# A change to a kernel

A Trainium2 kernel in raw Bass. Each change is traced through the code before it is run; then its result is given, and at the end why.

## The inputs

From the reference program:

~~~python
kernel_name = 'mk_prb_d1_jaxref_r8_9cd6d6'
~~~

The reference program's inputs, by name, type and shape:

~~~text
L0_attn_x: float32 [32, 256, 128]
L0_attn_W_x: float32 [256, 128]
L0_attn_b_x: float32 [256]
L0_attn_W_g: float32 [256, 128]
L0_attn_b_g: float32 [256]
L0_attn_conv_w: float32 [256, 1, 3]
L0_attn_conv_b: float32 [256]
L0_attn_A_raw: float32 [256, 16]
L0_attn_B_ssm: float32 [256, 16]
L0_attn_C_ssm: float32 [256, 16]
L0_attn_W_dt: float32 [256, 128]
L0_attn_b_dt: float32 [256]
L0_attn_W_out: float32 [128, 256]
L0_attn_b_out: float32 [128]
L0_attn_ln_g: float32 [128]
L0_attn_ln_b: float32 [128]
L0_ffn_W1: float32 [8, 128, 512]
L0_ffn_b1: float32 [8, 512]
L0_ffn_W2: float32 [8, 512, 128]
L0_ffn_b2: float32 [8, 128]
~~~

## The kernel

This version passes the check below. Parts that the changes do not touch are left out, as marked.

~~~python
from contextlib import ExitStack
import concourse.bass as bass
from concourse import mybir
ALU = mybir.AluOpType
ACT = mybir.ActivationFunctionType
AX_X = mybir.AxisListType.X
F32 = mybir.dt.float32
F32R = mybir.dt.float32r
BF16 = mybir.dt.bfloat16
I32 = mybir.dt.int32
U32 = mybir.dt.uint32
P = 128
Q = 32
NQ = P // Q
FT = 256
# ... lines 16 to 19 left out
def ssm_moe_layer(nc, x, W_x, b_x, W_g, b_g, conv_w, conv_b, A_raw, B_ssm, C_ssm, W_dt, b_dt,
                  W_out, b_out, ln_g, ln_b, W1, b1, W2, b2, out):
    B, L, D = x.shape
    H, S = A_raw.shape
    E, _, DFF = W1.shape
    assert D == P and H % P == 0 and DFF % P == 0 and L % P == 0
    NTOK = B * L
    NT = NTOK // P
    HB = H // P
    KB = DFF // P
    NC = L // Q
    BC = B * NC
    CH = 512
    NCH = NTOK // CH
    TPC = CH // P
    NG = P // NQ
    NPAIR = HB * NG // 2
# ... lines 37 to 42 stand in the diff
    XT8 = NT // 8
    GB = 4
    NGATE = B // GB
    FH = FT // P
# ... lines 47 to 50 left out
    with ExitStack() as ctx:
        def sb(name, shape, dt=F32):
# ... lines 53 to 67 stand in the diff
        READ = RB[:, 1, NGRP * NQ * S:NGRP * NQ * S + NPAIR * P].rearrange("p (r m) -> p r m", m=P)
        RR = sb("RR", [P, 7 * CH], F32R)
# ... lines 70 to 72 left out
        need = sb("need", [P, 1], I32)
        needr = sb("needr", [1, MAXT + 3], I32)
        xh = [RR[:, s * CH:(s + 1) * CH] for s in range(2)]
        xl = [RR[:, (2 + s) * CH:(3 + s) * CH] for s in range(2)]
        PW = RR[:, 4 * CH:4 * CH + 2 * 3 * HB * P].rearrange("p (v j m) -> p v j m", v=2, m=P)
        W1h = [RR[:, o * DFF:(o + 1) * DFF] for o in (0, 1, 4)]
        W1l = [RR[:, o * DFF:(o + 1) * DFF] for o in (2, 3, 5)]
        XT = sb("XT", [P, 2 * FT], F32R)
        XTF = sb("XTF", [P, 2 * FT])
        NTT = MAXT + 3
        TEXP = 25
        assert TEXP < NTOK // FT
        AR = sb("AR", [P, 11 * CH])
        ZERO = AR[:, 0:2 * CH]
        mb = [AR[:, (2 + s) * CH:(3 + s) * CH] for s in range(2)]
        eb = [AR[:, (4 + s) * CH:(5 + s) * CH] for s in range(2)]
        junk = AR[:, 6 * CH:7 * CH]
        W2S = [AR[:, s * DFF:(s + 1) * DFF].rearrange("p (k d) -> p k d", k=KB) for s in range(3)]
        RAWX = sb("RAWX", [P, DFF])
        W1RAW = [AR[:, 3 * CH:4 * CH], AR[:, 9 * CH:10 * CH], AR[:, 10 * CH:11 * CH], RAWX[:, :]]
        def raw_slot(k):
            return k + 1 if k < 2 else 0 if k % 2 == 0 else 3
        def raw_loads(k):
# ... lines 96 to 105 stand in the diff
        cw = sb("cw", [P, HB, 3])
        cwn = sb("cwn", [P, HB, 3])
        cbn = sb("cbn", [P, HB])
        WoT = sb("WoT", [P, HB, D])
        b2s = sb("b2s", [P, 3, D])
        b2p = sb("b2p", [P, D])
# ... lines 112 to 118 stand in the diff
        Araw = sb("Araw", [P, HB, S])
        Bssm = sb("Bssm", [P, HB, S])
# ... lines 121 to 130 left out
        mean = sb("mean", [P, NT])
        rstd = sb("rstd", [P, NT])
# ... lines 133 to 138 stand in the diff
        A32 = sb("A32", [P, NPAIR])
        AP2 = sb("AP2", [P, 2, NPAIR])
        half4 = sb("half4", [P, 2, NQ])
# ... lines 142 to 151 left out
        def carve(region, n, dt=F32):
            a = region[:, o[0]:o[0] + n]
            o[0] += n
            return a if dt == F32 else a.bitcast(dt)
        RC1 = RC[:, 1, :]
        WRAW = carve(RC1, (3 * HB + HB) * D).rearrange("p (j d) -> p j d", d=D)
        WT = carve(RC1, 3 * HB * P)
        WOP = carve(RC1, HB * P).rearrange("p (b h) -> p b h", b=HB)
        ST = carve(RC1, NT * 6).rearrange("p (t k) -> p t k", k=6)
        lt = [carve(RC1, NT) for _ in range(12)]
        xd = carve(RC1, 2 * NT).rearrange("p (t k) -> p t k", k=2)
        ti = carve(RC1, NT, I32)
        OH = carve(RC1, E * NT // 2, BF16)
        PI = carve(RC1, E * NT)
        PA = carve(RC1, E * NT)
        ONE = carve(RC1, E * NT)
# ... lines 168 to 172 left out
        e8i = carve(RC1, E, I32)
# ... lines 174 to 180 left out
        D0 = [AR[:, 0:2 * BC], RAWX[:, :]]
        SX = [AR[:, 2 * (n + 1) * BC:2 * (n + 2) * BC] for n in range(2)]
        NDUO = NPAIR // 2
        DPB = PPB // 2
        TB8 = 8
        NB8 = NT // TB8
        TC = TB8 * D
        def batch(region, k):
            return region[:, k * TC:(k + 1) * TC].rearrange("p (t d) -> p t d", d=D)
        NAR = NB8 // 2
        GA = [batch(AR[:, 3 * CH:], n) for n in range(NAR)] + [batch(RB[:, 0, NTOK // 2:], n) for n in range(NB8 - NAR)]
        TH = NTOK // 4
        VV = [batch(RB[:, 1, o4:], k) for o4 in (0, 2 * TH, TH, 3 * TH) for k in range(2)]
        assert NB8 == 8 and NG * P == NTOK // 2 and NG * NQ * S == NTOK // 4 and PPB * P == NTOK // 4
        PS = ctx.enter_context(nc.psum_tensor("PS", [P, 8, 512], F32))
        ps = [PS[:, n, :] for n in range(8)]
        XB = [batch(RC[:, 1, :], NB8 - NAR + n) for n in range(NAR)] + [batch(RB[:, 0, :], n) for n in range(NB8 - NAR)]
        def vpsum(t):
            return ps[(t // 4) % 8][:, (t % 4) * D:(t % 4 + 1) * D]
        def vv(t):
            return VV[t // TB8][:, t % TB8, :]
# ... lines 202 to 215 left out
        s_step = sem("pool_steps")
        s_step2 = sem("sync_steps")
# ... lines 218 to 227 left out
        s_wl = sem("weights_low_ready")
        s_vt = sem("vectors_transposed")
# ... lines 230 to 236 stand in the diff
        s_oh = sem("one_hot_ready")
        s_rank = sem("ranks_ready")
# ... lines 239 to 263 left out
        s_mat = sem("matrices_ready")
# ... lines 265 to 272 left out
        s_m1 = [sem(f"expert_{n}_hidden") for n in "ab"]
        s_re = [sem(f"expert_{n}_relu") for n in "ab"]
# ... lines 275 to 288 stand in the diff
        s_fy = sem("last_rstd_estimate")
        s_fr = sem("last_scales_ready")
        s_fn = sem("last_normalised")
        s_fo = sem("output_ready")
        s_out = sem("output_stored")
# ... lines 294 to 307 stand in the diff
                 (cw[:, :, :], conv_w.rearrange("(b p) o k -> p b (o k)", p=P)),
                 (Araw[:, :, :], A_raw.rearrange("(b p) s -> p b s", p=P)),
                 (Bssm[:, :, :], B_ssm.rearrange("(b p) s -> p b s", p=P)),
                 (Cssm[:, :, :], C_ssm.rearrange("(b p) s -> p b s", p=P)),
                 (lng[:, :], ln_g.rearrange("(o d) -> o d", o=1).broadcast_to([P, D])),
                 (lnb[:, :], ln_b.rearrange("(o d) -> o d", o=1).broadcast_to([P, D])),
                 (bo[:, :], b_out.rearrange("(o d) -> o d", o=1).broadcast_to([P, D]))]
# ... lines 315 to 322 stand in the diff
            eng.wait_ge(s_bnd, 1)
            return [0, *nc.values_load_multi_w_load_instructions(tsi[0:1, :], engines=(eng.engine,), min_val=1, max_val=MAXT)[1]]
# ... lines 325 to 343 stand in the diff
            sp.wait_ge(s_nra, QT)
            def store_xn(c):
                if c >= 2:
                    sp.wait_ge(s_xt[c % 2], c // 2)
                sp.dma_start(xn_v[:, c * TPC:(c + 1) * TPC, :], XN[:, c * TPC:(c + 1) * TPC, :]).then_inc(s_xnd, 16)
            def load_w1(k):
                sp.dma_start(W1RAW[raw_slot(k)], W1[k % E]).then_inc(s_w1[raw_slot(k)], 16)
            def load_w2(k):
                sp.dma_start(W2S[k % 3], W2[k % E].rearrange("(k p) d -> p k d", p=P)).then_inc(s_w2[k % 3], 16)
                sp.dma_start(b2s[:, k % 3, :], b2[k % E:k % E + 1, :].broadcast_to([P, D])).then_inc(s_w2[k % 3], 16)
            for c in range(6):
                store_xn(c)
            bounds = expert_bounds(sp)
            sp.wait_ge(s_need, 1)
            sp.dma_start(needr[:, :], need[0:MAXT + 3, 0:1], allow_slow_non_contiguous=True).then_inc(s_needr, 16)
# ... lines 359 to 361 left out
            def wait_rows(i):
                sp.wait_ge(s_ready, sp.value_load(needr[0:1, i], min_val=1, max_val=NT))
            def load_tile(t):
# ... lines 365 to 384 stand in the diff
                sp.wait_ge(s_min[hb], NCH)
            load_w1(2)
            load_w1(3)
            load_w2(2)
            for g in range(E):
                if 1 <= g < E - 1:
                    sp.wait_ge(s_m2, bounds[g])
# ... lines 392 to 396 left out
                        sp.wait_ge(s_wps, g - 1)
                    load_w1(g + 3)
# ... lines 399 to 416 stand in the diff
            sp.sem_inc(s_step2, 1)
            sp.wait_ge(s_tt, bounds[E] + 3)
# ... lines 419 to 429 stand in the diff
                load_xn(n)
            sp.wait_ge(s_yps, NPAIR)
            for n in range(NAR, NB8):
                load_xn(n)
            for n in range(NAR, NB8):
                load_x(n)
            for n in range(NB8 - 1):
                sp.wait_ge(s_fo, n + 1)
                sp.dma_start(out_v[:, n * TB8:(n + 1) * TB8, :], VV[n]).then_inc(s_out, 16)
            n = NB8 - 1
            for h in (1, 0):
                sp.wait_ge(s_fo, n + 2 - h)
                t = n * TB8 + 4 * h
                sp.dma_start(out_v[:, t:t + 4, :], VV[n][:, 4 * h:4 * h + 4, :]).then_inc(s_out, 16)
# ... lines 444 to 449 stand in the diff
            nc.gpsimd.iota(jr[:, :], [[-1, Q]], base=Q - 1, channel_multiplier=0,
                           allow_small_or_imprecise_dtypes=True).then_inc(s_jv, 1)
            nc.gpsimd.memset(identity[:, :], 0.0).then_inc(s_const, 1)
# ... lines 453 to 455 left out
            nc.gpsimd.affine_select(out=identity[:, :], in_=identity[:, :], compare_op=ALU.not_equal, fill=1.0, base=0,
                                    pattern=[[-1, P]], channel_multiplier=1).then_inc(s_const, 1)
            nc.gpsimd.affine_select(out=NUL, in_=NUL, compare_op=ALU.is_gt, fill=-1.0, base=0,
                                    pattern=[[1, P]], channel_multiplier=-1).then_inc(s_const, 1)
            nc.gpsimd.affine_select(out=cmask[:, :].rearrange("p (b c) -> p b c", c=NC),
                                    in_=cmask[:, :].rearrange("p (b c) -> p b c", c=NC), compare_op=ALU.is_gt,
                                    fill=0.0, base=0, pattern=[[0, B], [1, NC]], channel_multiplier=0).then_inc(s_const, 1)
# ... lines 463 to 468 stand in the diff
                                      WRAW[:, 3 * HB + hb, :].rearrange("p (w m a) -> p a m w", w=2, a=2)).then_inc(s_wpm, 1)
            for q in range(QT):
                pool.wait_ge(s_nmr, q + 1)
                for t in range(PIECES[q], PIECES[q + 1] - NACT[q]):
                    ins = nc.gpsimd.tensor_scalar(XN[:, t, :], XN[:, t, :], mean[:, t:t + 1], rstd[:, t:t + 1],
# ... lines 474 to 479 left out
                                            PW[:, 0, :, :].rearrange("p j m -> p (j m)").bitcast(F32), ALU.subtract).then_inc(s_wl, 1)
# ... lines 481 to 486 stand in the diff
                    pool.wait_ge(s_scat[t % NSLOT], 16 * (t // NSLOT))
                    pool.sem_inc(s_ready, 1)
                if t < NT:
# ... lines 490 to 496 stand in the diff
                pool.wait_ge(s_xtr, i + 1)
                nc.gpsimd.tensor_tensor(XT[:, FT:2 * FT], XTF[:, slot(i)], XT[:, 0:FT].bitcast(F32), ALU.subtract
                                        ).then_inc(s_xlo, 1)
            bounds = expert_bounds(pool)
            for g in range(E):
# ... lines 502 to 505 left out
                                            ).then_inc(s_wps, 1)
# ... lines 507 to 513 stand in the diff
                pool.wait_ge(s_b2, 3 * g + 2)
                pool.wait_ge(s_small, 16 * NSMALL)
# ... lines 516 to 546 stand in the diff
            nc.scalar.preload_act_table_set("natural_log_exp_and_others")
            act.dma_start(WRAW[:, 0:HB, :], W_dt.rearrange("(b p) d -> p b d", p=P)).then_inc(s_wraw, 16)
# ... lines 549 to 551 left out
            def quarter(q):
# ... lines 553 to 556 left out
                nc.scalar.activation(rstd[:, c], lt[5][:, c], ACT.Exp, scale=-0.5).then_inc(s_lny, 1)
            def high(s, i):
                act.wait_ge(s_xt[s], i + 1)
                if not isinstance(i, int) or i:
                    act.wait_ge(s_pr[2][HB - 1], i * 2 + (s - 1))
                nc.scalar.activation(xh[s], ps[s], ACT.Copy, accum_out=sumx[:, bass.ds(i * 2 + s, 1)]).then_inc(s_hi[s], 1)
            def normalise(q):
                act.wait_ge(s_nmr, q + 1)
                for t in range(PIECES[q + 1] - NACT[q], PIECES[q + 1]):
                    if t == NT - 12:
                        high(0, 0)
                        high(1, 0)
                    ins = nc.scalar.activation(XN[:, t, :], XN[:, t, :], ACT.Identity, scale=rstd[:, t:t + 1],
                                               bias=nmr[:, t:t + 1])
                ins.then_inc(s_nra, 1)
            def weights():
                act.wait_ge(s_wt, 4 * HB)
                PWH = PW[:, 0, :, :].rearrange("p j m -> p (j m)")
                for b, n in ((0, 4 * P), (1, 2 * P)):
                    w = slice(b * 4 * P, b * 4 * P + n)
                    nc.scalar.activation(WT[:, w], ps[b][:, 0:n], ACT.Copy).then_inc(s_wr, 1)
                    nc.scalar.activation(PWH[:, w], ps[b][:, 0:n], ACT.Copy).then_inc(s_wh, 1)
                nc.scalar.activation(WoT[:, :, :].rearrange("p b d -> p (b d)"), ps[3][:, 2 * P:4 * P], ACT.Copy).then_inc(s_wo, 1)
            for q in range(QT):
                quarter(q)
                if q == QT - 1:
                    act.wait_ge(s_vt, 1)
                    nc.scalar.activation(VC[:, :], ps[2][:, 0:8 + E * KB], ACT.Copy).then_inc(s_vc, 1)
# ... lines 585 to 587 left out
            def gate_input(c):
                for hb in range(HB):
                    act.wait_ge(s_pr[2][hb], c + 1)
                    nc.scalar.activation(RC[:, hb, bass.ds(c * CH, CH)], ps[6 + hb], ACT.Identity,
                                         bias=bg[:, hb:hb + 1]).then_inc(s_ge[hb], 1)
            def softplus(c, blocks=range(HB)):
                for hb in blocks:
# ... lines 595 to 597 left out
                    nc.scalar.activation(eb[hb], eb[hb], ACT.Ln, bias=1.0, accum_out=acc1[:, hb, bass.ds(c, 1)]
# ... lines 599 to 609 left out
            bounds = expert_bounds(act)
# ... lines 611 to 619 left out
            def high_weights(k):
                act.wait_ge(s_w1[raw_slot(k)], 16)
                nc.scalar.activation(W1h[k], W1RAW[raw_slot(k)], ACT.Copy).then_inc(s_wsh, 1)
            high_weights(0)
            act.wait_ge(s_tt, 1)
            nc.scalar.activation(XT[:, 0:FT], XTF[:, 0:FT], ACT.Copy).then_inc(s_xtr, 1)
# ... lines 626 to 632 left out
            RCF = RC[:, :, :].rearrange("p b t -> p (b t)")
            def gate_piece(n):
                z = RCF[:, bass.ds(n * (GB * L), GB * L)]
                nc.scalar.activation(z, z, ACT.Tanh, scale=0.5).then_inc(s_sig, 1)
            def place_tile(i):
                act.wait_ge(s_tt, i + 1)
                act.wait_ge(s_xlo, i)
                nc.scalar.activation(XT[:, 0:FT], XTF[:, slot(i)], ACT.Copy).then_inc(s_xtr, 1)
# ... lines 641 to 643 left out
            for g in range(E):
                if g == 2:
                    with act.If(bounds[2] < NPIECE):
                        with act.Fori(bounds[2], NPIECE) as n:
                            gate_piece(n)
                if 1 <= g < E - 1:
                    k = g + 2
                    act.wait_ge(s_m2, bounds[g])
                    act.wait_ge(s_w1[raw_slot(k)], 16 * raw_loads(k))
                    nc.scalar.activation(W1h[k % 3], W1RAW[raw_slot(k)], ACT.Copy).then_inc(s_wph, 1)
                with act.Fori(bounds[g], bounds[g + 1]) as i:
                    for n in range(2):
                        e = (g + n) % E
                        for k in range(KB):
                            if k % 2 == 0:
                                act.wait_ge(s_m1[n], i * KB + (k + 2))
                            nc.scalar.activation(HID[n][:, k, :], ps[2 * n + k // 2][:, (k % 2) * FT:(k % 2 + 1) * FT],
# ... lines 661 to 665 left out
                    with act.If(i == TEXP):
                        act.wait_ge(s_earg, 1)
# ... lines 668 to 676 stand in the diff
                    act.wait_ge(s_scan, q - 1)
                for k in range(2):
                    r = 2 * q + k
                    nc.scalar.activation(D0[q % 2][:, k * BC:(k + 1) * BC], cmask[:, :], ACT.Identity,
                                         scale=A32[:, r:r + 1]).then_inc(s_d0, 1)
            nc.scalar.preload_act_table_set("natural_log_exp_and_others")
            act.wait_ge(s_mat, 1)
            decay(0)
            decay(1)
            for r in range(NPAIR):
# ... lines 687 to 689 left out
                act.wait_ge(s_yps, r + 1)
                nc.scalar.activation(UT[hb][:, 2 * rp:2 * rp + 2, :],
                                     PS[:, 2 + 2 * (r % 3):4 + 2 * (r % 3), 0:BC], ACT.Copy).then_inc(s_yev, 1)
            def scale_groups(k):
                act.wait_ge(s_fr, k + 1)
                for g in range(CUT[k], CUT[k + 1]):
                    if g in VG:
                        continue
                    for t in range(4 * g, 4 * g + 4):
                        j = t - 4 * CUT[k]
                        ins = nc.scalar.activation(vv(t), vpsum(t), ACT.Copy, scale=fs[k % 3][3][:, j:j + 1])
                    ins.then_inc(s_fn, 1)
            for g in range(NT // 4):
                k = max(j for j in range(NF) if CUT[j] <= g)
                act.wait_ge(s_po, g + 1)
# ... lines 705 to 710 left out
                if g + 1 in CUT:
# ... lines 712 to 714 left out
                    nc.scalar.activation(f[2], f[0], ACT.Ln, scale=1.0 / D, bias=epst).then_inc(s_actl, 1)
                    act.wait_ge(s_actl, k + 1)
                    nc.scalar.activation(f[3], f[2], ACT.Exp, scale=-0.5).then_inc(s_fy, 1)
            scale_groups(NF - 1)
        @block.vector
        def _(dve):
# ... lines 721 to 742 left out
            def variance(st, m, v, t1, t2):
# ... lines 744 to 748 left out
                link(V.scalar_tensor_tensor(t1, v, 1.0 / D, t2, ALU.mult, ALU.add))
            def statistics(q):
                c = slice(PIECES[q], PIECES[q + 1])
                for t in range(PIECES[q], PIECES[q + 1]):
                    if t % XT8 == 0:
                        dve.wait_ge(s_x[t // XT8], 16)
                    ins = V.bn_stats(ST[:, t, :], XN[:, t, :])
# ... lines 756 to 765 left out
                V.scalar_tensor_tensor(lt[1][:, c], lt[3][:, c], 1.0 / D, lt[2][:, c], ALU.mult, ALU.add).then_inc(s_lnv, 1)
            def scales(q):
                c = slice(PIECES[q], PIECES[q + 1])
                link(V.tensor_tensor(xd[:, c, :], XN[:, c, 0:2], mean[:, c].rearrange("p (t o) -> p t o", o=1).broadcast_to(
# ... lines 770 to 780 left out
            link(V.tensor_tensor(xd, xd, rstd[:, :].rearrange("p (t o) -> p t o", o=1).broadcast_to([P, NT, 2]), ALU.mult))
# ... lines 782 to 784 left out
            link(V.scalar_tensor_tensor(f_, a_, ROUND, rnd.broadcast_to([P, NT]), ALU.add, ALU.subtract))
# ... lines 786 to 790 left out
            link(V.scalar_tensor_tensor(g_, g_, ROUND, rnd.broadcast_to([P, NT]), ALU.add, ALU.subtract))
            link(V.scalar_tensor_tensor(h_, g_, -float(E), f_, ALU.mult, ALU.add))
            dve.wait_ge(s_iot, 3)
            V.scalar_tensor_tensor(OH.rearrange("p (e t) -> p e t", e=E),
                                   h_.rearrange("p (o t) -> p o t", o=1).broadcast_to([P, E, NT]), float(NT),
                                   e64.rearrange("p (e o) -> p e o", o=1).broadcast_to([P, E, NT]),
                                   ALU.mult, ALU.is_equal).then_inc(s_oh, 1)
            def low(s, i):
                dve.wait_ge(s_hi[s], i + 1)
                V.tensor_tensor(xl[s], ps[s], xh[s].bitcast(F32), ALU.subtract).then_inc(s_lo[s], 1)
# ... lines 801 to 808 left out
            V.tensor_tensor(PA, ps[6], PI, ALU.add).then_inc(s_rkd, 1)
# ... lines 810 to 819 left out
            V.tensor_copy(posi[:, :], lt[10]).then_inc(s_pos, 1)
            dve.wait_ge(s_vc, 1)
            def clamp(c, hb):
# ... lines 823 to 825 left out
                V.scalar_tensor_tensor(mb[hb], ps[2 + hb], bdt[:, hb:hb + 1], softc.broadcast_to([P, CH]), ALU.add, ALU.min,
                                       accum_out=acc2[:, hb, bass.ds(c, 1)]).then_inc(s_min[hb], 1)
# ... lines 828 to 835 left out
            def tiles_to(n):
                for i in range(done[0], min(n, NTT)):
                    dve.wait_ge(s_xs, 16 * NQ * (i + 1))
# ... lines 839 to 841 left out
                    V.transpose(XTF[:, slot(i)].rearrange("p (k b) -> p k b", b=Q),
                                XSIN[:, slot(i)].rearrange("p (k a) -> p k a", a=Q)).then_inc(s_tt, 1)
# ... lines 844 to 893 left out
            bounds = expert_bounds(dve)
# ... lines 895 to 903 left out
            for hb in range(HB):
                for n in range(NGATE):
# ... lines 906 to 927 left out
                    if hb == 0 and n == 0:
                        dve.wait_ge(s_ready, NT)
# ... lines 930 to 944 left out
            link(V.tensor_scalar(dtv[:, :, 0], dtv[:, :, 0], 1.0 / NTOK, DT_MIN, ALU.mult, ALU.max))
# ... lines 946 to 953 left out
            for hb in range(HB):
                V.tensor_tensor(EX[:, hb], av[:, hb].broadcast_to([P, S, Q + 1]),
                                jv[:, :].rearrange("p (o j) -> p o j", o=1).broadcast_to([P, S, Q + 1]), ALU.mult)
                ins = V.tensor_tensor(ER[:, hb], av[:, hb].broadcast_to([P, S, Q]),
                                      jr[:, :].rearrange("p (o j) -> p o j", o=1).broadcast_to([P, S, Q]), ALU.mult)
            ins.then_inc(s_earg, 1)
            tiles_to(27)
            for n in range(3 * NTOK // 2 // CH):
                hb, c = (0, n * CH) if n < NCH // 2 else (1, n * CH - NTOK // 2)
                V.memset(RB[:, hb, c:c + CH], 0.0)
# ... lines 964 to 970 left out
            for b in range(HB):
                V.scalar_tensor_tensor(WoT[:, b, :], wmean[:, b:b + 1].broadcast_to([P, D]), -1.0 / D, WoT[:, b, :],
                                       ALU.mult, ALU.add)
            link(V.scalar_tensor_tensor(bo[:, :], wmean[:, HB:HB + 1].broadcast_to([P, D]), -1.0 / D, bo[:, :],
                                        ALU.mult, ALU.add))
            link(V.tensor_copy(bop[:, :], bo[:, :]))
            link(V.tensor_tensor(bor[:, :], bo[:, :], bop[:, :], ALU.subtract))
            V.tensor_copy(bop[Q:2 * Q, :], bor[Q:2 * Q, :])
            link(V.tensor_copy(bop[2 * Q:, :], bor[2 * Q:, :]))
            link(V.tensor_tensor(bor[2 * Q:, :], bor[2 * Q:, :], bop[2 * Q:, :], ALU.subtract))
            link(V.tensor_copy(bop[2 * Q:, :], bor[2 * Q:, :]))
            link(V.tensor_reduce(half4[:, :, :], identity[:, :].rearrange("p (q h s) -> p h q s", q=NQ, h=2), AX_X, ALU.add))
# ... lines 983 to 992 left out
            for hb in range(HB):
                ins = V.tensor_tensor(KT[:, hb], EX[:, hb, :, 0:Q].rearrange("p s j -> p j s"),
                                      sv2[:, hb, :].rearrange("p (o s) -> p o s", o=1).broadcast_to([P, Q, S]), ALU.mult)
# ... lines 996 to 1008 left out
            for q in range(NQ):
# ... lines 1010 to 1018 left out
            for hb in range(HB):
                ins = V.tensor_tensor(IE[:, hb], ER[:, hb],
                                      sv[:, hb, :].rearrange("p (s o) -> p s o", o=1).broadcast_to([P, S, Q]), ALU.mult)
            link(ins)
            link(V.transpose(TB[:, 0:HB * S * Q].rearrange("p (b g s) -> p b s g", b=HB, s=S), IE))
            INJ5 = INJ.rearrange("p (b g) (q s) -> p b g q s", b=HB, q=NQ)
            for q in range(NQ):
# ... lines 1026 to 1031 left out
            for hb in range(HB):
                for rep in range(Q // S):
                    V.tensor_tensor(RD[:, hb, 0:Q, rep * S:(rep + 1) * S],
                                    EX[:, hb, :, 1:Q + 1].rearrange("p s j -> p j s"),
                                    Cssm[:, hb, :].rearrange("p (o s) -> p o s", o=1).broadcast_to([P, Q, S]), ALU.mult)
# ... lines 1037 to 1044 left out
            for ab in range(2):
                for q in range(NQ):
# ... lines 1047 to 1056 left out
            dve.wait_ge(s_re[0], bounds[E] * KB)
            for n in range(2):
                ins = V.memset(ps[n][:, :].rearrange("p (b c) -> p b c", c=NC)[:, :, 0], 0.0)
            ins.then_inc(s_mat, 1)
            def y_piece(hb, n):
                if n == 0:
                    dve.wait_ge(s_yev, (hb + 1) * PPB)
                if hb == 0 and n >= NB8 - NAR:
                    dve.wait_ge(s_xb, n - (NB8 - NAR) + 1)
                w = BC // NYP
# ... lines 1067 to 1076 stand in the diff
                    dve.wait_ge(s_yps, 2 * q - 2)
                dve.wait_ge(s_d0, 2 * q + 2)
                dve.wait_ge(s_inj, q + 1)
                V.tensor_tensor_scan(SX[q % 2], D0[q % 2], ps[q % 2], 0.0, ALU.mult, ALU.add).then_inc(s_scan, 1)
                if q >= DPB:
                    y_piece(0, q - DPB)
                if q == 2:
                    tiles_to(NTT)
                if q in XQ:
                    add_x(XQ.index(q))
# ... lines 1087 to 1089 left out
            def scale_batch(k):
# ... lines 1091 to 1094 left out
                link(V.scalar_tensor_tensor(b_, sq, EPS * D, a, ALU.add, ALU.mult))
                link(V.scalar_tensor_tensor(a, b_, -0.5 / D, c15.broadcast_to([P, w]), ALU.mult, ALU.add))
# ... lines 1097 to 1106 left out
            def gain(n):
# ... lines 1108 to 1110 left out
                V.tensor_tensor(part, part, lng[:, :].rearrange("p (o d) -> p o d", o=1).broadcast_to([P, w, D]), ALU.mult
                                ).then_inc(s_fg, 1)
            def add_base(n):
# ... lines 1114 to 1116 left out
                V.tensor_tensor(VV[n], VV[n], GA[n], ALU.add).then_inc(s_fo, 1)
# ... lines 1118 to 1153 left out
            n = NB8 - 1
            for h in (1, 0):
                part = VV[n][:, 4 * h:4 * h + 4, :]
                if h == 1:
                    dve.wait_ge(s_fp, len(VG))
                    dve.wait_ge(s_xb, NB8)
# ... lines 1160 to 1162 left out
                V.tensor_tensor(part, part, GA[n][:, 4 * h:4 * h + 4, :], ALU.add).then_inc(s_fo, 1)
        @block.tensor
        def _(pe):
# ... lines 1166 to 1168 left out
            for n in range(4 * HB):
# ... lines 1170 to 1173 left out
                T.transpose(ps[bank][:, (n % 4) * P:(n % 4 + 1) * P], src, identity[:, :]).then_inc(s_wt, 1)
            pe.wait_ge(s_small, 16 * NSMALL)
            R = 8 + E * KB
            T.transpose(ps[2][:, 0:R], vrows[:, :], identity[0:R, 0:R]).then_inc(s_vt, 1)
            def transpose_chunk(s, i):
# ... lines 1179 to 1184 left out
                for t in range(TPC):
                    ins = T.transpose(ps[s][:, t * P:(t + 1) * P], XN[:, t0 + t, :], identity[:, :])
# ... lines 1187 to 1191 left out
            T.matmul(ps[6], NUL, OH, start=True, stop=True).then_inc(s_rank, 1)
            T.matmul(ps[7], ONEB, OH, start=True, stop=True).then_inc(s_rank, 1)
            def project(s, i, parts=range(3)):
                c = i * 2 + s
                pe.wait_ge(s_lo[s], i + 1)
                for j in parts:
                    free = (s_min, s_ue, s_ge)[j]
                    for hb in range(HB):
                        if not isinstance(c, int) or c:
# ... lines 1201 to 1213 left out
            bounds = expert_bounds(pe)
# ... lines 1215 to 1231 left out
            for g in range(E):
# ... lines 1233 to 1236 left out
                with pe.Fori(bounds[g], bounds[g + 1]) as i:
                    pe.wait_ge(s_xlo, i + 1)
                    for n in range(2):
                        slot = (g + n) % 3
# ... lines 1241 to 1244 left out
                        for k in range(KB):
# ... lines 1246 to 1249 left out
                            T.matmul(bank, W1l[slot][:, w], XT[:, 0:FT], start=False, stop=True).then_inc(s_m1[n], 1)
# ... lines 1251 to 1254 left out
                    for n in range(2):
                        slot = (g + n) % 3
                        if n == 1:
                            pe.wait_ge(s_w2[slot], 32 * ((g + 1) // 3 + 1))
                        for k in range(KB):
                            pe.wait_ge(s_re[n], i * KB + (k + 1))
# ... lines 1261 to 1264 left out
            pe.wait_ge(s_mat, 1)
# ... lines 1266 to 1282 left out
            for q in range(NDUO):
# ... lines 1284 to 1286 left out
                for k in range(2):
# ... lines 1288 to 1290 left out
                    if r == 1:
                        pe.wait_ge(s_ysb, bounds[E] + 1)
                        pe.sem_inc(s_step3, 1)
# ... lines 1294 to 1300 left out
                for k in range(2):
# ... lines 1302 to 1306 left out
                    ins.then_inc(s_yps, 1)
            def first_half(n):
                pe.wait_ge(s_ytr, n * NYP // (NT // 4) + 1)
# ... lines 1310 to 1319 left out
            def second_half(n):
                pe.wait_ge(s_ytr, NYP + n * NYP // (NT // 4) + 1)
                for t in range(4 * n, 4 * n + 4):
                    ins = T.matmul(vpsum(t), YT[1][:, t * P:(t + 1) * P], WoT[:, 1, :], start=False, stop=(t % 4 == 3))
                ins.then_inc(s_po, 1)
            first_half(0)
            first_half(1)
            pe.wait_ge(s_yev, NPAIR)
# ... lines 1328 to 1353 left out
~~~

## The check

Each version is built for the chip and then run in the instruction-level simulator with its race detector on. The run must end, and the outputs must be finite and agree with the reference within bounds. A version can fail by a data race, a semaphore race, a deadlock, NaN or inf, wrong values, a read of memory that it has not written, or a refusal by the build. The simulator fills memory that was never written with NaN and refuses most reads of bytes that still belong to an earlier tile. The race detector takes semaphore waits and drains, with what follows from them, as order. Queue order serves between TensorE's matmuls and transposes, except in the row-tile case below; on another engine it does not order a compute instruction's write after an earlier compute instruction's read, whatever the distance. It also counts as data races, when nothing orders them, two engines on one PSUM bank and 32-partition quadrant, reads included; two matmuls from different row tiles of one tiling mode into one bank and quadrant; and two Pool instructions in which different Q7 cores both read or both write the same 16 partitions, the cores being counted from each operand's start partition. A wait on an engine's compute instruction covers its earlier compute instructions. Most reads of SBUF or PSUM bytes last written under another tensor's name are refused, padding included.

## Change 1, to the kernel above

~~~diff
--- before.py
+++ after.py
@@ -37,6 +37,8 @@
     PPB = NG // 2
     MAXT = (NTOK + E * (FT - 1)) // FT
     ROWS = (MAXT + 3) * FT
+    DX = 144
+    DI = D + 1
     PIECES = [0, NT // 8, NT // 2, NT]
     QT = len(PIECES) - 1
     NACT = [6, 12, 23]
@@ -53,15 +55,17 @@
             return ctx.enter_context(nc.sbuf_tensor(name, shape, dt))
         def sem(name):
             return ctx.enter_context(nc.semaphore(name))
-        xs_dram = nc.dram_tensor("sorted_tokens", [ROWS, D], F32).ap()
-        ys_dram = nc.dram_tensor("sorted_outputs", [ROWS, D], F32).ap()
+        xs_dram = nc.dram_tensor("sorted_tokens", [ROWS, DX], F32).ap()
+        yt_dram = nc.dram_tensor("expert_outputs", [1 + NTOK, D], F32).ap()
         xn_dram = nc.dram_tensor("normalised_tokens", [NTOK, D], F32).ap()
-        RA = sb("RA", [P, NTOK])
+        RA = sb("RA", [P, (NT - 1) * DI + DX])
         RB = sb("RB", [P, HB, NTOK])
         RC = sb("RC", [P, HB, NTOK])
-        XN = RA[:, :].rearrange("p (t d) -> p t d", d=D)
-        UT = [RA[:, :].rearrange("p (g c) -> p g c", g=NG), RC[:, 0, :].rearrange("p (g c) -> p g c", g=NG)]
-        YT = [RC[:, 1, :], RA[:, :]]
+        XNI = RA[:, 0:NT * DI].rearrange("p (t d) -> p t d", d=DI)
+        XN = XNI[:, :, 0:D]
+        TOKEN = RA[:, 0:NT * DI].bitcast(I32).rearrange("p (t d) -> p t d", d=DI)[:, :, D]
+        UT = [RA[:, 0:NTOK].rearrange("p (g c) -> p g c", g=NG), RC[:, 0, :].rearrange("p (g c) -> p g c", g=NG)]
+        YT = [RC[:, 1, :], RA[:, 0:NTOK]]
         INTRA = RB[:, 0, 0:NTOK // 2].rearrange("p (g m) -> p g m", m=2 * Q)
         NGRP = HB * NG
         INJ = RB[:, 1, 0:NGRP * NQ * S].rearrange("p (g m) -> p g m", m=NQ * S)
@@ -96,10 +100,12 @@
             return sum(raw_slot(j) == raw_slot(k) for j in range(k + 1))
         HID = [AR[:, (4 + 2 * n) * CH:(6 + 2 * n) * CH].rearrange("p (k t) -> p k t", k=KB) for n in range(2)]
         XSIN = sb("XSIN", [P, 2 * FT])
-        YSB = AR[:, 8 * CH:9 * CH]
+        YIN = AR[:, 8 * CH:8 * CH + FT].rearrange("p (h d) -> p h d", h=FH)
+        YOUT = AR[:, 8 * CH + FT:9 * CH].rearrange("p (h d) -> p h d", h=FH)
         TG = AR[:, 9 * CH:11 * CH]
         identity = sb("identity", [P, P])
-        vrows = sb("vrows", [8 + E * KB, P])
+        bor = sb("bor", [P, D])
+        vrows = bor[0:8 + E * KB, :]
         VC = sb("VC", [P, 8 + E * KB])
         bx, bg, bdt, cb = (VC[:, 2 * n:2 * n + 2] for n in range(4))
         B1C = VC[:, 8:8 + E * KB].rearrange("p (e k) -> p e k", e=E)
@@ -112,7 +118,6 @@
         lng = sb("lng", [P, D])
         lnb = sb("lnb", [P, D])
         bo = sb("bo", [P, D])
-        bor = sb("bor", [P, D])
         bop = sb("bop", [P, D], BF16)
         first = sb("first", [P, P], BF16)
         bdtm = sb("bdtm", [P, HB])
@@ -133,6 +138,9 @@
         nmr = sb("nmr", [P, NT])
         posi = sb("posi", [P, NT], U32)
         tsi = sb("tsi", [P, E], I32)
+        NID = 4
+        idr = sb("idr", [P, NID * FH], I32)
+        idx = sb("idx", [P, FH], I32)
         consts = sb("consts", [P, 4])
         epst, softc, c15, rnd = (consts[:, n:n + 1] for n in range(4))
         cmask = sb("cmask", [P, B * NC], BF16)
@@ -230,7 +238,6 @@
         s_vc = sem("vectors_ready")
         s_zero = sem("zero_tile_ready")
         s_fill = sem("sorted_tokens_cleared")
-        s_fily = sem("sorted_outputs_cleared")
         s_wo = sem("out_weights_ready")
         s_wr = sem("weights_copied")
         s_rkd = sem("ranks_read")
@@ -275,14 +282,17 @@
         s_m2 = sem("expert_output_summed")
         s_ysb = sem("expert_output_in_sbuf")
         s_yad = sem("expert_bias_added")
-        s_yst = sem("expert_output_stored")
+        s_tok = sem("token_numbers_ready")
+        s_ids = sem("token_numbers_of_tile_loaded")
+        s_idc = sem("token_numbers_of_tile_in_place")
+        s_osc = sem("expert_output_scattered")
         s_inj = sem("injection_ready")
         s_d0 = sem("decay_row_ready")
         s_scan = sem("states_ready")
         s_yps = sem("pair_output_ready")
         s_yev = sem("pair_output_in_sbuf")
         s_ytr = sem("y_piece_transposed")
-        s_gat = [sem(f"expert_outputs_gathered_{n}") for n in range(NB8)]
+        s_gat = [sem(f"expert_outputs_loaded_{n}") for n in range(NB8)]
         s_xr = [sem(f"x_reloaded_{n}") for n in range(NB8)]
         s_po = sem("projection_out_ready")
         s_sq = sem("last_squares_summed_scalar")
@@ -294,14 +304,13 @@
         x_v = x.rearrange("b (s p) d -> p (b s) d", p=P)
         out_v = out.rearrange("b (s p) d -> p (b s) d", p=P)
         xn_v = xn_dram.rearrange("(t p) d -> p t d", p=P)
-        xs_v = xs_dram.rearrange("(t k b) (q a) -> q t b k a", k=FT // Q, b=Q, q=NQ)
-        ys_v = ys_dram.rearrange("(t h p) d -> t p h d", h=FH, p=P)
+        xs_v = xs_dram[:, 0:D].rearrange("(t k b) (q a) -> q t b k a", k=FT // Q, b=Q, q=NQ)
+        xs_i = xs_dram.bitcast(I32).rearrange("(t h p) d -> t p h d", h=FH, p=P)[:, :, :, D:D + 1]
+        yt_v = yt_dram[1:1 + NTOK, :].rearrange("(t p) d -> p t d", p=P)
         xs_z = xs_dram.rearrange("(p r) d -> p (r d)", p=P)
-        ZR = 2 * CH // D
+        ZR = 2 * CH // DX
         XSR = ROWS // P
         NZ = -(-XSR // ZR)
-        YR = (ROWS - NTOK) // P
-        NY = -(-YR // ZR)
         small = [(vrows[0:2, :], b_x.rearrange("(b p) -> b p", p=P)), (vrows[2:4, :], b_g.rearrange("(b p) -> b p", p=P)),
                  (vrows[4:6, :], b_dt.rearrange("(b p) -> b p", p=P)), (vrows[6:8, :], conv_b.rearrange("(b p) -> b p", p=P)),
                  (vrows[8:8 + E * KB, :], b1.rearrange("e (k p) -> (e k) p", p=P)),
@@ -315,8 +324,8 @@
         NSMALL = len(small)
         def slot(i):
             return bass.ds((i & 1) * FT, FT)
-        def tile_of(region, i):
-            return region[:, slot(i)].rearrange("p (h d) -> p h d", h=FH)
+        def id_slot(i):
+            return idr[:, bass.ds((i & (NID - 1)) * FH, FH)]
         def gate_cols(n):
             return slice(n * GB * L, (n + 1) * GB * L)
         def expert_bounds(eng):
@@ -325,19 +334,14 @@
         block = ctx.enter_context(nc.Block())
         @block.sync
         def _(sp):
-            sp.sem_inc(s_yst, 32)
             for q in range(8):
                 sp.dma_start(XN[:, q * XT8:(q + 1) * XT8, :], x_v[:, q * XT8:(q + 1) * XT8, :]).then_inc(s_x[q], 16)
             for dst, src in small:
                 sp.dma_start(dst, src, allow_slow_non_contiguous=True).then_inc(s_small, 16)
             sp.wait_ge(s_zero, 1)
             for n in range(NZ):
-                w = min(ZR, XSR - n * ZR) * D
-                sp.dma_start(xs_z[:, n * ZR * D:n * ZR * D + w], ZERO[:, 0:w]).then_inc(s_fill, 16)
-            for n in range(NY):
-                w = min(ZR, YR - n * ZR) * D
-                sp.dma_start(ys_dram[NTOK:ROWS, :].rearrange("(p r) d -> p (r d)", p=P)[:, n * ZR * D:n * ZR * D + w],
-                             ZERO[:, 0:w]).then_inc(s_fily, 16)
+                w = min(ZR, XSR - n * ZR) * DX
+                sp.dma_start(xs_z[:, n * ZR * DX:n * ZR * DX + w], ZERO[:, 0:w]).then_inc(s_fill, 16)
             for k in range(2):
                 sp.dma_start(W1RAW[raw_slot(k)], W1[k]).then_inc(s_w1[raw_slot(k)], 16)
             sp.wait_ge(s_nrm, QT)
@@ -365,20 +369,23 @@
                 for q in range(NQ):
                     part = xs_v[q][t] if isinstance(t, int) else xs_v[q][bass.ds(t, 1)].rearrange("o b k a -> b (o k) a")
                     sp.dma_start(XSIN[Q * q:Q * q + Q, slot(t)].rearrange("p (k a) -> p k a", a=Q), part).then_inc(s_xs, 16)
+                ids = xs_i[t] if isinstance(t, int) else xs_i[bass.ds(t, 1)].rearrange("o p h d -> p (o h) d")
+                sp.dma_start(id_slot(t).rearrange("p (h o) -> p h o", o=1), ids, allow_slow_non_contiguous=True).then_inc(s_ids, 16)
             wait_rows(slice(0, 1))
             load_tile(0)
             sp.wait_ge(s_fill, 16 * NZ)
-            sp.wait_ge(s_fily, 16 * NY)
             for s in range(2):
                 load_w2(s)
             wait_rows(slice(1, 2))
             sp.wait_ge(s_xs, 16 * NQ)
+            sp.wait_ge(s_ids, 16)
             load_tile(1)
             for c in range(12, NCH):
                 store_xn(c)
             sp.wait_ge(s_tt, 1)
             wait_rows(slice(2, 3))
             sp.wait_ge(s_xs, 2 * 16 * NQ)
+            sp.wait_ge(s_ids, 2 * 16)
             load_tile(2)
             for hb in range(HB):
                 sp.wait_ge(s_exp[hb], NCH)
@@ -399,18 +406,19 @@
                 with sp.Fori(bounds[g], bounds[g + 1]) as i:
                     sp.wait_ge(s_xs, i * (16 * NQ) + 3 * 16 * NQ)
                     sp.sem_inc(s_step2, 1)
+                    sp.wait_ge(s_ids, i * 16 + 3 * 16)
+                    sp.sem_inc(s_step2, 1)
                     sp.wait_ge(s_tt, i + 2)
                     sp.sem_inc(s_step2, 1)
                     wait_rows(bass.ds(i + 3, 1))
                     sp.sem_inc(s_step2, 1)
                     load_tile(i + 3)
-                    sp.wait_ge(s_yad, i + 1)
+                    sp.wait_ge(s_idc, i + 1)
                     sp.sem_inc(s_step2, 1)
-                    sp.wait_ge(s_yst, i * 16 + 32)
-                    sp.sem_inc(s_step2, 1)
-                    sp.dma_start(ys_v[bass.ds(i, 1)].rearrange("o p h d -> p (o h) d"), tile_of(YSB, i)).then_inc(s_yst, 16)
             def load_x(n):
                 sp.dma_start(XB[n], x_v[:, n * TB8:(n + 1) * TB8, :]).then_inc(s_xg[n], 16)
+            def load_base(n):
+                sp.dma_start(GA[n], yt_v[:, n * TB8:(n + 1) * TB8, :]).then_inc(s_gat[n], 16)
             def load_xn(n):
                 sp.dma_start(VV[n], xn_v[:, n * TB8:(n + 1) * TB8, :]).then_inc(s_xr[n], 16)
             sp.wait_ge(s_xs, bounds[E] * (16 * NQ) + 3 * 16 * NQ)
@@ -419,11 +427,13 @@
             sp.sem_inc(s_xs, 16 * NQ * (NTT - NTOK // FT - 3))
             sp.wait_ge(s_m2, bounds[E])
             sp.sem_inc(s_step2, 1)
-            sp.wait_ge(s_yst, bounds[E] * 16 + 32)
-            sp.sem_inc(s_step2, 1)
             sp.wait_ge(s_mat, 1)
             for n in range(NAR):
                 load_x(n)
+            sp.wait_ge(s_osc, bounds[E] * (16 * FH))
+            sp.sem_inc(s_step2, 1)
+            for n in range(NB8):
+                load_base(n)
             sp.wait_ge(s_yps, PPB)
             sp.wait_ge(s_xnd, 16 * NCH)
             for n in range(NAR):
@@ -444,6 +454,7 @@
             sp.wait_ge(s_out, 16 * (NB8 + 1))
         @block.gpsimd
         def _(pool):
+            pool.sem_inc(s_yad, 1)
             nc.gpsimd.memset(ZERO, 0.0).then_inc(s_zero, 1)
             nc.gpsimd.iota(jv[:, :], [[1, Q + 1]], base=0, channel_multiplier=0,
                            allow_small_or_imprecise_dtypes=True).then_inc(s_jv, 1)
@@ -463,6 +474,8 @@
             for dst, pattern, base, step in ((tile1, [[0, 1]], 1, 1), (tile256, [[0, 1]], FT, FT), (e64, [[NT, E]], 0, 0)):
                 nc.gpsimd.iota(dst, pattern, base=base, channel_multiplier=step, allow_small_or_imprecise_dtypes=True
                                ).then_inc(s_iot, 1)
+            nc.gpsimd.memset(RA[:, NT * DI:], 0.0).then_inc(s_tok, 1)
+            nc.gpsimd.iota(TOKEN, [[P, NT]], base=1, channel_multiplier=1).then_inc(s_tok, 1)
             pool.wait_ge(s_wraw, 64)
             for hb in range(HB):
                 nc.gpsimd.tensor_copy(WOP[:, hb, :].rearrange("p (a m w) -> p a m w", a=2, w=2),
@@ -481,6 +494,7 @@
             pool.wait_ge(s_nrm, QT)
             pool.wait_ge(s_nra, QT)
             pool.wait_ge(s_pos, 1)
+            pool.wait_ge(s_tok, 2)
             pool.wait_ge(s_fill, 16 * NZ)
             for t in range(NT + NSLOT):
                 if t >= NSLOT:
@@ -490,7 +504,7 @@
                     if t >= TPC:
                         progress = (s_min[0], s_min[1], s_ue[0], s_ue[1])[t % TPC]
                         pool.wait_ge(progress, min(t // TPC, NCH - 2))
-                    nc.gpsimd.indirect_dma_start(out=xs_dram, in_=XN[:, t, :], in_offset=None,
+                    nc.gpsimd.indirect_dma_start(out=xs_dram, in_=RA[:, t * DI:t * DI + DX], in_offset=None,
                                                  out_offset=bass.IndirectOffsetOnAxis(ap=posi[:, t:t + 1], axis=0)
                                                  ).then_inc(s_scat[t % NSLOT], 16)
             def low_part(i):
@@ -507,7 +521,7 @@
                 pool.wait_ge(s_w2[g % 3], 32 * (g // 3 + 1))
                 pool.wait_ge(s_w2[(g + 1) % 3], 32 * ((g + 1) // 3 + 1))
                 if g >= 1:
-                    pool.wait_ge(s_yad, bounds[g])
+                    pool.wait_ge(s_yad, bounds[g] + 1)
                 nc.gpsimd.tensor_tensor(b2p[:, :], b2s[:, g % 3, :], b2s[:, (g + 1) % 3, :], ALU.add).then_inc(s_b2, 1)
                 pool.wait_ge(s_b2, 3 * g + 1)
                 nc.gpsimd.tensor_scalar(b2p[:, :], b2p[:, :], 0.5, 0.0, ALU.mult, ALU.add).then_inc(s_b2, 1)
@@ -516,31 +530,28 @@
                 nc.gpsimd.tensor_tensor(b2p[:, :], b2p[:, :], lnb[:, :], ALU.add).then_inc(s_b2, 1)
                 pool.wait_ge(s_b2, 3 * g + 3)
                 with pool.Fori(bounds[g], bounds[g + 1]) as i:
+                    pool.wait_ge(s_ids, i * 16 + 16)
+                    nc.gpsimd.tensor_copy(idx[:, :], id_slot(i)).then_inc(s_idc, 1)
                     pool.wait_ge(s_ysb, i + 2)
-                    nc.gpsimd.tensor_tensor(tile_of(YSB, i), tile_of(YSB, i), b2p[:, :].rearrange("p (o d) -> p o d", o=1).broadcast_to([P, FH, D]),
+                    nc.gpsimd.tensor_tensor(YOUT, YIN, b2p[:, :].rearrange("p (o d) -> p o d", o=1).broadcast_to([P, FH, D]),
                                             ALU.add).then_inc(s_yad, 1)
+                    pool.wait_ge(s_idc, i + 1)
+                    pool.sem_inc(s_step, 1)
+                    pool.wait_ge(s_yad, i + 2)
+                    pool.sem_inc(s_step, 1)
+                    for h in range(FH):
+                        nc.gpsimd.indirect_dma_start(out=yt_dram, in_=YOUT[:, h, :], in_offset=None,
+                                                     out_offset=bass.IndirectOffsetOnAxis(ap=idx[:, h:h + 1], axis=0)
+                                                     ).then_inc(s_osc, 16)
                     with pool.If(i >= NLOW - 2):
                         with pool.If(i < bounds[E] - 1):
                             low_part(i + 2)
+                    pool.wait_ge(s_osc, i * (16 * FH) + 16 * FH)
+                    pool.sem_inc(s_step, 1)
             pool.wait_ge(s_m2, bounds[E])
             pool.sem_inc(s_step, 1)
             pool.wait_ge(s_tt, bounds[E] + 3)
             pool.sem_inc(s_xlo, NTT - NTOK // FT)
-            pool.wait_ge(s_yst, bounds[E] * 16 + 32)
-            pool.sem_inc(s_step, 1)
-            pool.wait_ge(s_mat, 1)
-            early = 6 * NPAIR // 5
-            for n in range(NB8):
-                for t in range(TB8):
-                    k = n * TB8 + t
-                    if 3 <= k < early:
-                        pool.wait_ge(s_yps, 5 * k // 6 - 1)
-                    elif k >= early + 4:
-                        pool.wait_ge(s_po, (k - early) // 2 - 1)
-                    nc.gpsimd.indirect_dma_start(out=GA[n][:, t, :], out_offset=None, in_=ys_dram,
-                                                 in_offset=bass.IndirectOffsetOnAxis(
-                                                     ap=posi[:, n * TB8 + t:n * TB8 + t + 1], axis=0),
-                                                 compute_op=ALU.bypass).then_inc(s_gat[n], 16)
         @block.scalar
         def _(act):
             act.sem_inc(s_ysb, 1)
@@ -668,9 +679,9 @@
                         nc.scalar.activation(EX, EX, ACT.Exp).then_inc(s_eexp, 1)
                         nc.scalar.activation(ER, ER, ACT.Exp).then_inc(s_eexp, 1)
                     act.wait_ge(s_m2, i + 1)
-                    act.wait_ge(s_yst, i * 16 + 16)
+                    act.wait_ge(s_yad, i + 1)
                     for h in range(FH):
-                        ins = nc.scalar.activation(YSB[:, bass.ds((i & 1) * FT + h * D, D)], ps[5 + h][:, 0:D], ACT.Copy, scale=0.5)
+                        ins = nc.scalar.activation(YIN[:, h, :], ps[5 + h][:, 0:D], ACT.Copy, scale=0.5)
                     ins.then_inc(s_ysb, 1)
             def decay(q):
                 if q >= 2:
@@ -1067,10 +1078,10 @@
                 V.transpose(YT[hb][:, n * w * Q:(n + 1) * w * Q].rearrange("p (c i) -> p c i", i=Q),
                             UT[hb][:, :, n * w:(n + 1) * w].rearrange("p g c -> p c g")).then_inc(s_ytr, 1)
             def add_x(n):
-                dve.wait_ge(s_gat[n], 16 * TB8)
+                dve.wait_ge(s_gat[n], 16)
                 dve.wait_ge(s_xg[n], 16)
                 V.tensor_tensor(GA[n], GA[n], XB[n], ALU.add).then_inc(s_xb, 1)
-            XQ = (DPB - 3, DPB - 1, DPB + 2, DPB + 5)
+            XQ = (DPB - 5, DPB - 4, DPB - 3, DPB - 2)
             dve.wait_ge(s_m2, bounds[E])
             for q in range(NDUO):
                 if q >= 2:
~~~

### Trace

1. The hunks in order.
 - DX=144 and DI=129 are added. `xs_dram` becomes [ROWS, 144], `ys_dram` is replaced by `yt_dram` [1+NTOK, 128], and RA grows to 63·129+144 = 8271 words.
 - XN becomes a stride-129 view, with the TOKEN column at word 128.
 - YSB splits into YIN and YOUT, and vrows aliases bor. idr and idx are new.
 - Semaphores: s_fily and s_yst go; s_tok, s_ids, s_idc and s_osc come.
 - SP: the fill changes width, an id load joins `load_tile`, the store is dropped, and `load_base` is new.
 - Pool: initial s_yad increment, token iota, 144-word scatter, per-tile scatter of outputs; the gathers are dropped.
 - ACT waits on s_yad; DVE waits for 16 on s_gat, and XQ moves.

2. Sizes. The asserts give NT=64, NTOK=8192, S=16, and NPAIR=32 with HB=2. E=8 follows from adding `ps[6]` to the PI of E*NT words (512). MAXT = 10232//256 = 39, ROWS = 10752, FH=2. Space: RA +316 bytes, idr +32, idx +8, vrows −512, so the total shrinks even with small padding.

3. Fill. ZR = 1024//144 = 7, XSR = 84, NZ = 12, w = 1008 ≤ 1024. 12·7 = 84 rows per partition, so every word of `xs_dram` is zeroed, the id column included. Pool waits `s_fill, 16 * NZ` before any scatter, and SP waits for it before W2 lands on ZERO's bytes.

4. TOKEN. The iota gives 1 + p + 128t in int32, the row of that token in `yt_dram`. Do the x loads hit it? They write words 0..127 of each 129, the iota word 128: disjoint. The tail of 15 words is memset. The last scatter reads 63·129 = 8127 to 8271, exactly the end. Earlier scatters also read 15 words of the next tile; s_nmr work is finished behind `s_nrm, QT` and `s_nra, QT`, and `s_tok, 2` covers the tail and numbers. Raw DMA bits keep the integers.

5. Does vrows in bor clash? vrows is loaded, transposed by PE (s_vt), copied by ACT (s_vc), and DVE waits `s_vc, 1` long before writing bor. The bytes keep one name, and bor is written in full before its later reads.

6. Id loads on SP. Load 0 is followed by wait 16, load 1 by wait 32, then load 2. Trip 0 waits 48 before load 3; trip i waits 16i+48. One id DMA is in flight, so Pool's `i * 16 + 16` cannot be met by a later load's partial counts. Slot reuse: load i+3 writes slot (i−1)&3, and trip i−1 of SP ended with `s_idc >= i`, after the copy of tile i−1. At i=0, slot 3 is fresh. The largest tile is 38+3 = 41, the last of 42. The final id load is never waited for, but nothing reuses its slot.

7. YIN. ACT trip i waits `s_yad >= i+1`. At i=0 the initial increment meets it; at i=5 it needs 6, the add of trip 4, which read YIN. Pool's add waits `s_ysb, i + 2`, with ACT's initial increment. A single YIN is therefore handed over both ways. b2p is rewritten after `bounds[g] + 1`, the last add of the previous group.

8. YOUT and idx. Before the scatters Pool waits `s_idc >= i+1` and `s_yad >= i+2`. At the trip's end it waits `s_osc >= 32i+32`, the sum of everything issued, so shared counting is sound. Only then can idx or YOUT be overwritten. Operands are legal: SBUF source, DRAM destination, int32 offsets up to 8192 < 8193, and a 512-byte row.

9. Could this cycle? Pool trip i needs ysb(i), ACT needs yad(i−1), and SP's id load for tile i was issued three trips before (or before the loop). low_part(i+2) comes after the scatters are issued and before the osc wait, the same place relative to the add. SP's s_idc wait needs only Pool trip i's first copy. No ring of waits is visible.

10. SP used to wait for s_yad in each trip; now it waits for s_idc, which is earlier. Does a b2s or W2S load get ahead of a reader? The copy of any trip in group g follows `s_b2, 3 * g + 3` on Pool, so the bias reads are over, and W2S reuse has `s_m2, bounds[g]`. The s_step2 increments stay at five per trip.

11. Padding rows carry id 0, so they all write row 0 of `yt_dram`. Duplicate indices in one scatter leave one writer's data, per the Trainium skill's DMA page; row 0 is never loaded, since `yt_v` starts at row 1. But are h=0 and h=1 ordered? If an expert's last tile holds under 128 tokens, both halves write row 0, and no wait stands between them; one queue gives no order of completion. The values cannot matter. Whether the detector compares the runtime rows of two scatters is not shown: the xs scatters already overlap in flight but never share a row. This stays an open risk.

12. `load_base`. SP waits s_m2, s_mat and `s_osc >= bounds[E]*32` first. All 8192 tokens are real rows of the sorted tiles, so rows 1..8192 are all written. GA[2] covers AR 7CH..9CH, over YIN and YOUT, whose last readers finished by that osc wait. The other AR pieces lie over HID and W1RAW, finished by s_m2 and s_mat. SX and D0 stay below 3CH.

13. The removed gathers also had s_yps and s_po pacing. GA[4..7] sit in RB[:, 0, 4096:8192]; INTRA uses the lower half, INJ and READ use RB[:, 1]. No printed access after s_mat uses the upper half apart from GA. The carves at 168–180 are left out, so other temporaries cannot be placed.

14. DVE: DPB=8, so XQ = 3, 4, 5, 6. `y_piece(0, 4)` runs at q=12 and needs s_xb ≥ 1, now met earlier. Each s_gat[n] gets one DMA, so 16 is full. XB[0..3] are loaded after s_mat, before the base loads, and neither depends on q≥3. UT[0] and YT[1] use RA[0:8192] once scattering has ended, behind DVE's `s_ready, NT`.

15. Weighing. No certain fault appears in addresses, counts or handshakes. The riskiest new access is the pair of scatters both touching dump row 0 (a data race if runtime rows are compared); no line orders it, only its unread contents make it harmless. The other overlaps, YOUT and idx, are closed by `pool.wait_ge(s_osc, i * (16 * FH) + 16 * FH)`. A pass is the forecast, with a data race the main alternative.

Verdict before the run: it passes the check (chance of passing: 66 in 100).

### Result

The version failed with a data race.

~~~text
RaceCondition: Single-core race (core 0)
WRITE(expert_outputs) without proper synchronization with prior op WRITE(expert_outputs) that updates expert_output_scattered to 720, but this WRITE only waited on expert_output_scattered >= 704. Both are SDMA packets (numbered per (queue, engine) ring, over the whole run, in the order their producers registered them): prior is packets on SWDGE queue 0 (qPoolDynamic) engines 0,1,2,3,4,5,6,7,8,9,10,11,12,13,14,15 (#108 on engine 0); current is packets on SWDGE queue 0 (qPoolDynamic) engines 0,1,2,3,4,5,6,7,8,9,10,11,12,13,14,15 (#109 on engine 0): the two DMAs spray these bytes over their engin [cut]
Prior Instruction I-1806 :  PL DMACopy out=[dt.float32@expert_outputs_set:[[128, 8193], [1, 128]]] in=[dt.float32@AR_set+4352:[[5632, 128], [1, 128]], dt.int32@idx_set:[[2, 128], [1, 1]], R[Pool_last_index_1804]] queue=qPoolDynamic mode=Copy oob_is_err=True cce_op=AluOpType.bypass single_packet=False ant_dge_precooked=False  update:S[expert_output_scattered]+=16
Current Instruction I-1809 :  PL DMACopy out=[dt.float32@expert_outputs_set:[[128, 8193], [1, 128]]] in=[dt.float32@AR_set+4480:[[5632, 128], [1, 128]], dt.int32@idx_set+1:[[2, 128], [1, 1]], R[Pool_last_index_1807]] queue=qPoolDynamic mode=Copy oob_is_err=True cce_op=AluOpType.bypass single_packet=False ant_dge_precooked=False  update:S[expert_output_scattered]+=16
~~~

## Trying a fix

Step 11 found this fault. In trip 22, I-1806 (`idx` column 0) brings `expert_output_scattered` to 32·22 + 16 = 720. I-1809 (column 1) has waited only for 704, trip 21's total. The repair puts a wait for the first scatter's full count before the second.

~~~diff
--- before.py
+++ after.py
@@ -541,4 +541,7 @@
                     pool.sem_inc(s_step, 1)
                     for h in range(FH):
+                        if h:
+                            pool.wait_ge(s_osc, i * (16 * FH) + 16 * h)
+                            pool.sem_inc(s_step, 1)
                         nc.gpsimd.indirect_dma_start(out=yt_dram, in_=YOUT[:, h, :], in_offset=None,
                                                      out_offset=bass.IndirectOffsetOnAxis(ap=idx[:, h:h + 1], axis=0)
~~~

The new wait asks for 32i + 16, which only the first scatter can complete, since the previous trip ended at 32i. The second scatter then follows every write to row 0, and no new cycle arises because a DMA needs nothing further from Pool. The remaining risks are one more register expression in the loop and faults after trip 22, mainly in the base loads over AR and RB, whose left-out users cannot all be checked. A pass is likelier. Chance of passing: 76 in 100.

The patched version passed the check.

The pass confirms that ordering the two halves clears the race and that nothing else after trip 22 fails; the patched version was not run on a chip. The patch cures the fault: the second scatter waits for the first one's full count. It gives up their overlap in each trip, though only tiles with padding in both halves need the order. The printed code shows no other place to mend.

## Why change 1 failed

The rule comes from the message and the DMA page: one queue does not order two DMAs' writes, and the completion semaphore does. Before the change each trip stored its tile with one DMA to rows of its own, so no row was shared.

A chip would not be harmed (not run): `yt_v` starts at row 1, so row 0 is never read, and the DMA page reports repeated indices as lost writes only.

The trace in hindsight. Step 11 had the exact pair, but let "The values cannot matter" soften the verdict, although a data race needs no wrong value.

It also left open whether runtime rows are compared. The `xs_dram` scatters of the passing kernel, several in flight through `s_scat[t % NSLOT]` if `NSLOT`, whose value is not printed, is above 1, argued against a comparison of whole tensors, and the run bears that out: 22 trips passed before the race. With rows compared, what remained was whether some group's last tile held under 128 tokens. With E = 8 groups that was likely, though the drawn inputs are not printed.

Step 15 misweighed this as a pass. Step 8 is right about order between trips, but says nothing about order between the two scatters inside one. The recounted numbers (8271 words, 12 fills, five `s_step2` increments, XQ = 3 to 6) hold. The patched version keeps the shared row and orders its writers.

To carry over. When a change scatters padding rows to a dump row, check whether two scatters in flight can both name that row. An unread destination spares the values, but the race detector still counts the unordered writes.
